# A change to a kernel

A Trainium2 kernel in raw Bass. Each change is traced through the code before it is run; then its result is given, and at the end why.

## The inputs

From the reference program:

~~~python
kernel_name = 'mk_gps_d2_gnn_r8_344d21'
~~~

The reference program's inputs, by name, type and shape:

~~~text
x: float32 [1250, 1024]
src: int32 [21250]
dst: int32 [21250]
L0_gnn_rms_w: float32 [1024]
L0_gnn_W_down: float32 [1024, 256]
L0_gnn_Wl: float32 [256, 256]
L0_gnn_Wr: float32 [256, 256]
L0_gnn_att: float32 [4, 64]
L0_gnn_W_up: float32 [256, 1024]
L0_mix_Wq: float32 [1024, 1024]
L0_mix_bq: float32 [1024]
L0_mix_Wk: float32 [1024, 1024]
L0_mix_bk: float32 [1024]
L0_mix_Wv: float32 [1024, 1024]
L0_mix_bv: float32 [1024]
L0_mix_Wo: float32 [1024, 1024]
L0_mix_bo: float32 [1024]
L0_ffn_gate_w: float32 [1024, 8]
L0_ffn_w1: float32 [8, 1024, 512]
L0_ffn_w2: float32 [8, 512, 1024]
L1_gnn_W_self0: float32 [1024, 1024]
L1_gnn_W_neigh0: float32 [1024, 1024]
L1_gnn_b0: float32 [1024]
L1_gnn_W_self1: float32 [1024, 1024]
L1_gnn_W_neigh1: float32 [1024, 1024]
L1_gnn_b1: float32 [1024]
L1_mix_w_qkv: float32 [1024, 3072]
L1_mix_w_o: float32 [1024, 1024]
L1_ffn_Wg: float32 [1024, 8]
L1_ffn_W1: float32 [8, 1024, 256]
L1_ffn_W2: float32 [8, 256, 1024]
~~~

## The kernel

This version passes the check below. Parts that the changes do not touch are left out, as marked.

~~~python
import math
import concourse.bass as bass
from concourse import mybir
from contextlib import ExitStack
F32 = mybir.dt.float32
F32R = mybir.dt.float32r
BF16 = mybir.dt.bfloat16
F16 = mybir.dt.float16
I32 = mybir.dt.int32
U32 = mybir.dt.uint32
ALU = mybir.AluOpType
ACT = mybir.ActivationFunctionType
AX = mybir.AxisListType
N = 1250
D = 1024
P = 128
R = 125
T = N // R
KD = D // P
# ... lines 20 to 31 left out
class Link:
    def __init__(self, eng, sem, base=0):
        self.eng, self.sem, self.base, self.count = eng, sem, base, 0
# ... lines 35 to 38 left out
class Phase:
    def __init__(self, nc, name):
        self.nc, self.name, self.ctx, self.held = nc, name, ExitStack(), []
# ... lines 42 to 48 left out
    def sb(self, name, shape, dt):
        return self.ctx.enter_context(self.nc.sbuf_tensor(f"{self.name}_{name}", shape, dt))
    def ps(self, name, shape, dt=F32):
        return self.ctx.enter_context(self.nc.psum_tensor(f"{self.name}_{name}", shape, dt))
    def sem(self, name):
        self.held.append(self.nc.alloc_semaphore(f"{self.name}_{name}"))
        return self.held[-1]
    def sems(self, name, n):
        return [self.sem(f"{name}{i}") for i in range(n)]
# ... lines 58 to 68 left out
class Fill:
    def __init__(self, ph, scores):
        self.hole = ph.sb("hole", [R, HOLE], F32)
        self.s_fill = ph.sem("filled")
        to = scores.rearrange("(t p s) h -> t p (s h)", p=R, s=N)
        self.left = [to[t][:, a * N:(a + 1) * N].rearrange("p (i c) -> p i c", c=HOLE)
                     for t in range(T) for a in range(HEADS)]
        self.count = LANDED * len(self.left)
# ... lines 77 to 80 left out
def norm_phase(nc, name, src, act_hi, act_lo, ident, dst=None, rms=None, normalize=True, load=None, counts=None):
    with Phase(nc, name) as ph:
# ... lines 83 to 91 left out
        s_x = ph.sems("x_in", 2)
        s_var, s_dev, s_y = ph.sem("var"), ph.sem("dev"), ph.sem("y")
        s_tr, s_hi, s_lo = ph.sem("tr"), ph.sem("hi"), ph.sem("lo")
        s_out = ph.sems("out", 2)
# ... lines 96 to 98 left out
        with nc.Block() as block:
            @block.sync
            def _(sp):
# ... lines 102 to 110 left out
                ahead = 6 if dst is not None else T
# ... lines 112 to 131 left out
            def _(dve):
# ... lines 133 to 159 left out
                def remainder(i):
                    for h in range(2):
                        dve.wait_ge(s_hi, 2 * i + h + 1)
                        for b in range(2):
                            cols = slice(4 * b, 4 * b + 4)
                            at = bass.ds(2 * R * i + R * h, R)
# ... lines 166 to 233 left out
HID = 256
HEADS = 4
HD = HID // HEADS
# ... lines 237 to 249 left out
DEEP = 3
# ... lines 251 to 255 left out
KH = HID // P
XW = HD + 2
ROW = HID + HEADS
SLOPE = 0.2
def mm3(pe, out, lhs, rhs, first, last):
    pe.matmul(out, lhs[0], rhs[0], start=first, stop=False)
# ... lines 262 to 272 stand in the diff
        rms_w, w_down, wl, wr, att = self.sources
        sp.dma_start(self.wd[:, :, :], w_down.rearrange("(k p) n -> p k n", p=P)).then_inc(self.s_w, 16)
        sp.dma_start(self.gain[:, :], rms_w.rearrange("(k p) -> p k", p=P),
                     allow_slow_non_contiguous=True).then_inc(self.s_w, 16)
        for j, w in enumerate((wl, wr)):
            sp.dma_start(self.wlr[:, :, j * HID:(j + 1) * HID], w.rearrange("(k p) n -> p k n", p=P)).then_inc(self.s_wlr, 16)
        sp.dma_start(self.attb[:, :], att.rearrange("(o h) d -> o (h d)", o=1).to_broadcast([P, HID])).then_inc(self.s_att, 16)
def gat_project_phase(nc, act_hi, act_lo, rms, weights, xl, xr, loops, fill):
    with Phase(nc, "proj") as ph:
        wd, gain, wlr, attb = weights.wd, weights.gain, weights.wlr, weights.attb
        s_w, s_wlr, s_att = weights.s_w, weights.s_wlr, weights.s_att
        wd_hi, wd_lo = (ph.sb(f"wd_{s}", [P, KD, HID], F32R) for s in ("hi", "lo"))
        wlr_hi, wlr_lo = (ph.sb(f"wlr_{s}", [P, KH, 2 * HID], F32R) for s in ("hi", "lo"))
        d_hi, d_lo = (ph.sb(f"down_{s}", [P, KH, N], F32R) for s in ("hi", "lo"))
        out = ph.sb("out", [R, 2, 2, ROW], F32)
        self_ = ph.sb("self", [R, ROW], F32)
        slope = wd[:, 0:4, :].rearrange("p (k j) n -> p k (j n)", k=KH)
        lin = ph.sb("lin", [P, KH, 2 * HEADS], F32)
        lin_hi, lin_lo = (ph.sb(f"lin_{s}", [P, KH, 2 * HEADS], F32R) for s in ("hi", "lo"))
# ... lines 292 to 298 left out
        s_xm, s_xo, s_st = ph.sem("xm"), ph.sem("xo"), ph.sems("st", 2)
        units = [(m, c) for m in range(KH) for c in range(len(CHUNKS))]
        with nc.Block() as block:
# ... lines 302 to 311 left out
            def _(dve):
                dve.wait_ge(s_w, 32)
                for k in range(KD):
                    dve.tensor_scalar(wd[:, k, :], wd[:, k, :], gain[:, k:k + 1], None, ALU.mult).then_inc(s_gain, 1)
# ... lines 316 to 323 left out
                dve.tensor_tensor(wd[:, 0:4, :],
                                  wlr[:, :, :].rearrange("p k (j n) -> p (k j) n", j=2),
                                  attb[:, :].unsqueeze(1).to_broadcast([P, 2 * KH, HID]), ALU.mult).then_inc(s_lin, 1)
# ... lines 327 to 349 left out
            def _(act):
                act.wait_ge(s_gain, KD)
                act.activation(wd_hi[:, :, :], wd[:, :, :], ACT.Copy).then_inc(s_whi, 1)
                act.wait_ge(s_wlr, 32)
                act.activation(wlr_hi[:, :, :], wlr[:, :, :], ACT.Copy).then_inc(s_whi, 1)
# ... lines 355 to 395 left out
class Edges:
    def __init__(self, ph, src, dst, att, xl, xr, scores, loops):
        self.src, self.dst, self.att, self.xl, self.xr = src, dst, att, xl, xr
        self.scores, self.loops, self.fill = scores, loops, None
        self.idx = ph.sb("idx", [P, 3, ET], I32)
        self.gl = ph.sb("gl", [P, RING, EB, ROW], F32)
        self.gr = ph.sb("gr", [P, RING, EB, ROW], F32)
        self.attb = ph.sb("attb", [P, HID], F32)
        self.e = ph.sb("e", [P, ET, HEADS], F32)
        self.s_idx, self.s_att, self.s_cell = ph.sem("idx"), ph.sem("att"), ph.sem("cell")
        self.s_e, self.s_sc = ph.sem("e"), ph.sem("sc")
        self.s_g, self.s_link = ph.sems("g", RING), ph.sem("link")
# ... lines 408 to 431 left out
    def at(self, j, k):
        return bass.IndirectOffsetOnAxis(ap=self.idx[:, j, k:k + 1].bitcast(U32), axis=0)
    def gather(self, pool, b, j):
# ... lines 435 to 437 left out
        for row, (buf, x) in enumerate(((self.gl, self.xl), (self.gr, self.xr))):
            pool.indirect_dma_start(buf[:, slot, j, :], None, x, self.at(row, EB * b + j)).then_inc(self.s_g[slot], 16)
    def scatter(self, pool, b, j):
# ... lines 441 to 444 left out
        pool.indirect_dma_start(self.scores, self.at(2, k), self.e[:, k, :], None).then_inc(self.s_sc, 16)
# ... lines 446 to 478 left out
class EdgeTurns:
    def __init__(self, edges, dve, first):
        self.edges, self.dve, self.u = edges, dve, first
    def left(self):
        return self.u < BATCHES
    def step(self):
# ... lines 485 to 494 left out
        dve.tensor_tensor(score, score, gl[:, :, HID:], ALU.add).then_inc(e.s_e, 1)
# ... lines 496 to 499 left out
class Counts:
    def __init__(self, ph, src, dst, ident, edges, fill):
        self.src, self.dst, self.ident, self.edges, self.fill = src, dst, ident, edges, fill
        self.rows_i = ph.sb("rows_i", [PAIRS, 2, 2 * R], I32)
        self.rows = ph.sb("rows", [PAIRS, 2, 2 * R], F32)
        self.ends = ph.sb("ends", [R, 2, 2, 2 * PAIRS], F32)
        self.local = ph.sb("local", [R, T, 2, 2 * PAIRS], F32)
        self.lim = ph.sb("lim", [PAIRS, 2], F32)
        self.lim_diag = ph.sb("lim_diag", [PAIRS, 2, PAIRS], F32)
        self.ones = ph.sb("ones", [PAIRS, T], F32)
        self.one = ph.sb("one", [R, 1], F32)
        self.first = ph.sb("first", [T, 2], F32)
        self.tile_i = ph.sb("tile_i", [T, 1], I32)
        self.group_i = ph.sb("group_i", [T, GROUPS, HOTS_DEEP // 2], I32)
        self.group = ph.sb("group", [T, GROUPS, HOTS_DEEP // 2], F32)
        self.out_of = ph.sb("out_of", [T, 2, PAIRS], F32)
        self.before = ph.sb("before", [T, T], F32)
        self.span = ph.sb("span", [T, 4], F32)
        self.span_i = ph.sb("span_i", [T, 4], I32)
        self.node_i = ph.sb("node_i", [R, N], I32)
        self.node = ph.sb("node", [R, N], F16)
        self.nil = ph.sb("nil", [R, N], BF16)
        self.pm = ph.ps("pm", [P, 2, BANK])
        self.s_rows, self.s_f, self.s_tr, self.s_ends = ph.sem("rows"), ph.sem("f"), ph.sem("tr"), ph.sem("ends")
        self.s_iota, self.s_link, self.s_lim, self.s_pl = ph.sem("iota"), ph.sem("link"), ph.sem("lim"), ph.sem("pl")
        self.s_num, self.s_base, self.s_span = ph.sem("num"), ph.sem("base"), ph.sem("span")
        self.s_nil, self.s_const, self.s_local = ph.sem("nil"), ph.sem("const"), ph.sem("local")
    def load(self, sp):
        for j, a in enumerate((self.src, self.dst)):
            sp.dma_start(self.rows_i[:, j, :], a.rearrange("(q e) -> q e", e=2 * R)).then_inc(self.s_rows, 16)
        self.edges.sync(sp)
# ... lines 531 to 541 left out
    def vector(self, dve):
# ... lines 543 to 582 left out
        self.edges.vector(dve)
    def tensor(self, pe):
        pm, rows, ones, span, before = self.pm, self.rows, self.ones, self.span, self.before
# ... lines 586 to 595 left out
                            start=True, stop=True)
        ins.then_inc(self.s_pl, 1)
        pe.wait_ge(self.s_num, 1)
        pe.matmul(pm[0:T, 1, 2 * PAIRS:2 * PAIRS + 1], before[:, :], span[:, 2:3], start=True, stop=True) \
          .then_inc(self.s_base, 1)
# ... lines 601 to 607 stand in the diff
        hot_s = ph.sb("hot_s", [R, TURN, N], BF16)
        hot_d = ph.sb("hot_d", [R, TURN, R], BF16)
        off = ph.sb("off", [R, TURN, R], F32)
        a_sb = ph.sb("a_sb", [R, 2, N], F32)
# ... lines 612 to 614 left out
        s_over, s_heavy = ph.sem("over"), ph.sem("heavy")
        pa = ph.ps("pa", [R, 3, BANK])
        pt = ph.ps("pt", [R, 3, BANK])
        s_hot, s_used, s_a, s_cp = ph.sem("hot"), ph.sem("used"), ph.sem("a"), ph.sem("cp")
        s_at, s_sb, s_st, s_link = ph.sem("at"), ph.sem("sb"), ph.sem("st"), ph.sem("link")
        s_off, s_row = ph.sem("off"), ph.sem("row")
        with nc.Block() as block:
# ... lines 622 to 627 stand in the diff
                sp.wait_ge(s_st, LANDED * T)
            @block.gpsimd
            def _(pool):
                edges.gpsimd(pool, 0, COUNT_BATCHES)
            @block.vector
            def _(dve):
                link = Link(dve, s_link)
                dve.wait_ge(counts.s_span, 1)
                dve.wait_ge(counts.s_local, T)
                todo = edges.turns(dve, 0)
# ... lines 638 to 648 left out
                link(dve.tensor_reduce(deg_inv[:, :], deg[:, :, :], AX.X, ALU.add))
                link(dve.tensor_reduce(over[:, :], deg_inv[:, :], AX.X, ALU.max))
                dve.tensor_scalar(over[:, :], over[:, :], EXACT, None, ALU.is_gt).then_inc(s_over, 1)
                link(dve.tensor_scalar(deg_inv[:, :], deg_inv[:, :], 1.0, None, ALU.max))
                link(dve.reciprocal(deg_inv[:, :], deg_inv[:, :]))
                dve.wait_ge(s_heavy, 1)
                link(dve.tensor_scalar(heavy[:, :], pm[0:1, 0, 0:1], 1.0, None, ALU.min))
            @block.scalar
            def _(act):
# ... lines 658 to 671 left out
                act.wait_ge(counts.s_span, 1)
                act.wait_ge(counts.s_local, T)
                act.wait_ge(counts.s_const, 4)
# ... lines 675 to 700 left out
            def _(pe):
                pe.sem_inc(s_used, TURN)
                pe.wait_ge(counts.s_nil, 1)
                pe.wait_ge(counts.s_span, 1)
# ... lines 705 to 735 left out
class GateTile:
    COLS = HEADS * XW
    def __init__(self, ph, rows, dst, gate_w, prob, ident, pt, po):
        self.rows, self.prob, self.ident, self.pt, self.po = rows, prob, ident, pt, po
        self.dst = dst.rearrange("(t p) c -> t p c", p=R)
        self.gate_w = gate_w
        self.y = ph.sb("y", [R, 2, D], F32)
        self.act = [ph.sb(f"act_{s}", [P, 2, KD, R], F32R) for s in ("hi", "lo")]
        self.gate = ph.sb("gate", [P, KD, E_N], F32)
        self.parts = ph.sb("gate_parts", [P, KD, 2, E_N], F32R)
        self.stats = ph.sb("stats", [R, 2, 6], F32)
        self.mv = ph.sb("mv", [R, 2], F32)
        self.var, self.half, self.rstd, self.power = (ph.sb(x, [R, 1], F32) for x in ("var", "half", "rstd", "power"))
        self.s_gate, self.s_ghi, self.s_glo = ph.sem("gate"), ph.sem("ghi"), ph.sem("glo")
        self.s_link, self.s_power, self.s_var, self.s_dev = ph.sem("norm_link"), ph.sem("power"), ph.sem("var"), ph.sem("dev")
        self.s_y, self.s_tr, self.s_hi, self.s_lo = ph.sem("y"), ph.sem("turned"), ph.sem("turned_hi"), ph.sem("turned_lo")
        self.s_mm, self.s_out, self.s_prob = ph.sem("scored"), ph.sems("y_out", 2), ph.sem("prob")
    def load(self, sp):
        sp.dma_start(self.gate[:, :, :], self.gate_w.rearrange("(k p) e -> p k e", p=P)).then_inc(self.s_gate, 16)
# ... lines 755 to 760 left out
    def rounded_gate(self, act):
        act.wait_ge(self.s_gate, 16)
        act.activation(self.parts[:, :, 0, :], self.gate[:, :, :], ACT.Copy).then_inc(self.s_ghi, 1)
# ... lines 764 to 796 left out
    def turn(self, pe, n, r):
# ... lines 798 to 805 left out
    def part(self, s, n, r):
        return self.act[s][:, n % 2, 2 * r:2 * r + 2, :].rearrange("p k r -> p (k r)")
    def rounded(self, act, n, r):
# ... lines 809 to 811 left out
        act.activation(self.part(0, n, r), self.turned(4 * n + r), ACT.Copy).then_inc(self.s_hi, 1)
# ... lines 813 to 832 left out
def gat_phase(nc, scores, at, xl, ident, w_up, bias, part, dst, normed, gate_w, prob_out):
    with Phase(nc, "gat") as ph:
# ... lines 835 to 838 left out
        top = ph.sb("top", [R, DEEP, HEADS], F32)
# ... lines 840 to 844 left out
        raw = ph.sb("raw", [P, KH, D], F32)
        up = [ph.sb(f"up_{s}", [P, KH, D], F32R) for s in ("hi", "lo")]
        bb = ph.sb("bias", [R, D], F32)
# ... lines 848 to 854 left out
        s_sc, s_cnt, s_loop, s_top = ph.sems("sc", DEEP), ph.sems("cnt", DEEP), ph.sem("loop"), ph.sem("top")
        s_p, s_pt, s_w, s_o = ph.sem("p"), ph.sem("pt"), ph.sem("w"), ph.sem("o")
        s_res, s_rt, s_hi, s_lo, s_link = ph.sem("res"), ph.sem("rt"), ph.sem("hi"), ph.sem("lo"), ph.sem("link")
        s_raw, s_uhi, s_ulo, s_bias = ph.sem("raw"), ph.sem("uhi"), ph.sem("ulo"), ph.sem("bias")
        s_rows, s_biased, s_up, s_add, s_st = ph.sems("rows", ROWS), ph.sem("biased"), ph.sem("up"), ph.sem("add"), ph.sems("st", ROWS)
# ... lines 860 to 865 left out
        with nc.Block() as block:
            @block.sync
            def _(sp):
# ... lines 869 to 884 left out
                sp.dma_start(raw[:, :, :], w_up.rearrange("(k p) n -> p k n", p=P)).then_inc(s_raw, 16)
# ... lines 886 to 906 left out
            def _(pool):
# ... lines 908 to 915 left out
                pool.wait_ge(s_bias, LANDED)
# ... lines 917 to 1026 left out
            def _(act):
                def exp(t, a):
# ... lines 1029 to 1031 left out
                    act.activation(prob[:, a % 2, :], sc[:, t % DEEP, :, a], ACT.Exp, bias=top[:, t % DEEP, a:a + 1]).then_inc(s_p, 1)
# ... lines 1033 to 1048 left out
                for t in range(T + 3):
# ... lines 1050 to 1060 left out
                    if t == 0:
                        act.wait_ge(s_raw, 16)
                        act.activation(up[0][:, :, :], raw[:, :, :], ACT.Copy).then_inc(s_uhi, 1)
# ... lines 1064 to 1149 left out
PAIR = 2 * HD
SLABS = D // PAIR
NC = len(CHUNKS)
QW = CHUNKS[0][1]
WCHUNKS = 6
# ... lines 1155 to 1161 stand in the diff
        for t in range(T):
            flat += [(g - 1, "n", t)] if g and t < NC else []
            flat += [(g, "kv", t)]
        flat += [(g, "q", 1), (g, "q", 2)]
        flat += [(g, "w", c) for c in W_ORDER[:2] if g + 1 < SLABS] + [(g, "pair", 0)]
        flat += [(g, "w", c) for c in W_ORDER[2:] if g + 1 < SLABS]
    flat += [(SLABS - 1, "n", j) for j in range(NC)]
    units = [("q", 0)] + [("kv", t) for t in range(T)] + [("q", 1), ("q", 2)]
# ... lines 1170 to 1176 stand in the diff
        q = [ph.sb(f"q_{s}", [P, N], F32R) for s in ("hi", "lo")]
        y, num = output.y, output.num
        neg = ph.sb("neg", [P, 2, QW], F32)
        ex = ph.sb("ex", [P, 2, QW], F32)
        sums_f = ph.sb("sums_f", [P, 2 * PAIR], F32)
        sums = [ph.sb(f"sums_{s}", [P, 2 * PAIR], F32R) for s in ("hi", "lo")]
        one = ph.sb("one", [R, PAIR], F32)
        eps = ph.sb("eps", [P, 1], F32)
        if has_y:
            bias_q = ph.sb("bias_q", [P, SLABS], F32)
            bias_less = ph.sb("bias_less", [P, SLABS], F32)
            bias_more = ph.sb("bias_more", [P, SLABS], F32)
# ... lines 1189 to 1195 stand in the diff
        s_neg, s_less, s_rec = ph.sem("neg"), ph.sem("less"), ph.sem("rec")
        s_st, s_one, s_zero, s_both = ph.sems("st", NC), ph.sem("one"), ph.sem("zero"), ph.sem("both")
        def unit(g, kind, j):
            return NU * g + units.index((kind, j))
        def w_at(g, c):
            return WCHUNKS * g + W_ORDER.index(c) + 1
        def width(kind, j):
            return (R, 2 * PAIR) if kind == "kv" else (P, CHUNKS[j][1])
        def w_part(c):
            if c >= 4:
                return [x[:, 4 * (c - 4):4 * (c - 4) + 4, :] for x in w_q]
            if flip:
                return [x[:, 4 * (c % 2):4 * (c % 2) + 4, (c // 2) * PAIR:(c // 2 + 1) * PAIR] for x in w_kv]
            return [x[:, 2 * c:2 * c + 2, :] for x in w_kv]
        def w_raw(c, b):
            if flip:
                return bank[b][:, :].rearrange("p (k n) -> p k n", n=PAIR)
            return raw[:, BANK * c:BANK * c + BANK].rearrange("p (k n) -> p k n", n=PAIR if c >= 4 else 2 * PAIR)
        at, used = {}, []
        for s in flat:
            if s[1] == "pair" or (s[1] == "w" and not flip):
                continue
            for x in [s, (s[0], "d", s[2])] if s[1] == "n" else [s]:
                at[x] = (len(used) % BANKS, used[-BANKS] if len(used) >= BANKS else None)
                used.append(x)
        def bank_of(s):
            return at.get(s, (0,))[0]
        with nc.Block() as block:
            @block.sync
            def _(sp):
                def load(g):
                    cols = slice(g * PAIR, (g + 1) * PAIR)
                    for j, m in ((2, wq), (0, wk), (1, wv)):
                        if flip:
                            if g:
                                sp.wait_ge(s_w, w_at(g - 1, 2 * j + 1))
                            sp.dma_start(raw[:, j * D:(j + 1) * D], m[cols, :]).then_inc(s_raw[j], 16)
                            continue
                        if g and j != 1:
                            sp.wait_ge(s_wlo, w_at(g - 1, 5 if j == 2 else 3))
                        to = raw[:, 2 * D:].rearrange("p (k n) -> p k n", n=PAIR) if j == 2 else \
                            raw[:, 0:2 * D].rearrange("p (k n) -> p k n", n=2 * PAIR)[:, :, j * PAIR:(j + 1) * PAIR]
                        sp.dma_start(to, m[:, cols].rearrange("(k p) n -> p k n", p=P)).then_inc(s_raw[j], 16)
                def bias(g):
                    if g:
                        sp.wait_ge(s_y, T * g)
# ... lines 1242 to 1248 stand in the diff
                    bias(0)
                load(1)
                for g in range(SLABS):
                    if g:
                        for j, (o, n) in enumerate(CHUNKS):
                            sp.wait_ge(s_num, NC * (g - 1) + j + 1)
                            sp.dma_start(mixt[(g - 1) * P:g * P, o:o + n], num[:, o:o + n]).then_inc(s_st[j], 16)
                    if has_y and g + 1 < SLABS:
                        bias(g + 1)
                    if g + 2 < SLABS:
                        load(g + 2)
                    if g == SLABS - 1:
                        output.load(sp, 0)
                for j in range(NC):
                    sp.wait_ge(s_st[j], 16 * (SLABS - 1))
                output.load_parts(sp, mixt)
            @block.gpsimd
            def _(pool):
# ... lines 1267 to 1269 left out
                if edges is not None:
                    edges.gpsimd(pool, COUNT_BATCHES, MIX_END)
            @block.vector
            def _(dve):
                def room(U):
                    if U >= 3:
                        dve.wait_ge(s_lo, U - 2)
                def start(g, kind, j):
                    if kind == "kv" and has_y:
                        U = unit(g, kind, j)
                        if j == 0:
                            dve.wait_ge(s_bias, 32 * g + 32)
# ... lines 1282 to 1285 left out
                def middle(g, kind, j):
# ... lines 1287 to 1314 left out
                    elif kind == "n":
                        o, n = CHUNKS[j]
                        if g == SLABS - 1:
                            dve.wait_ge(s_n, NC * g + j + 1)
                            dve.tensor_copy(output.last[:, o:o + n], bank[bank_of((g, "n", j))][:, 0:n]).then_inc(s_num, 1)
# ... lines 1320 to 1322 left out
                def finish(g, kind, j):
                    if kind in ("kv", "q"):
# ... lines 1325 to 1333 left out
                        else:
                            dve.tensor_tensor(kv[1][:, j, 0:PAIR], y[0:R, U % 3, 0:PAIR],
                                              kv[0][:, j, 0:PAIR].bitcast(F32), ALU.subtract)
                            dve.tensor_tensor(kv[1][:, j, PAIR:n], bank[bank_of((g, kind, j))][0:R, PAIR:n],
                                              kv[0][:, j, PAIR:n].bitcast(F32), ALU.subtract).then_inc(s_lo, 1)
# ... lines 1339 to 1350 left out
                if has_y:
                    dve.wait_ge(s_bq, 16)
# ... lines 1353 to 1370 left out
            def _(act):
                def start(g, kind, j):
# ... lines 1373 to 1394 left out
                    elif kind == "w":
                        if flip:
                            act.wait_ge(s_w, w_at(g + 1, j))
                        else:
                            if g >= 0:
                                act.wait_ge(s_kv if j < 4 else s_q, (T if j < 4 else NC) * (g + 1))
                            for x in ((0, 1) if j < 4 else (2,)):
                                act.wait_ge(s_raw[x], 16 * g + 32)
# ... lines 1403 to 1439 left out
            def _(pe):
# ... lines 1441 to 1454 left out
                for g, kind, j in flat:
# ... lines 1456 to 1475 left out
                    elif kind == "w" and flip:
                        if j % 2 == 0:
                            pe.wait_ge(s_raw[j // 2], 16 * g + 32)
# ... lines 1479 to 1500 left out
class Turned:
    RINGS, HALVES = 4, 3
    def __init__(self, ph, src, act_hi, act_lo, ident, room, wide, s_room, s_done):
        self.rows, self.act_hi, self.act_lo, self.ident = src.rearrange("(t p) c -> t p c", p=R), act_hi, act_lo, ident
        self.room, self.wide, self.s_room, self.s_done = room, wide, s_room, s_done
        self.s_in = ph.sems("turn_in", self.RINGS)
        self.s_tr, self.s_hi, self.s_lo = ph.sem("turned"), ph.sem("turned_hi"), ph.sem("turned_lo")
    def tile(self, t):
        return self.room[t % self.RINGS][0:R, 0:D]
    def load(self, sp, t):
        if t >= self.RINGS:
            sp.wait_ge(self.s_tr, 2 * (t - self.RINGS) + 2)
        else:
            sp.wait_ge(self.s_room, KD)
        move_rows(sp, self.tile(t), self.rows[t], self.s_in[t % self.RINGS])
    def tensor(self, pe, t):
        pe.wait_ge(self.s_in[t % self.RINGS], LANDED * (t // self.RINGS + 1))
        for h in range(2):
# ... lines 1519 to 1521 left out
            for k in range(4):
                at = (4 * h + k) * P
                ins = pe.transpose(self.wide[v % self.HALVES][:, k * R:(k + 1) * R], self.tile(t)[:, at:at + P],
                                   self.ident[0:R, 0:R])
            ins.then_inc(self.s_tr, 1)
    def scalar(self, act, t):
        act.wait_ge(self.s_done, (NSLAB - 1) * T + t + 1)
        for h in range(2):
            v = 2 * t + h
            act.wait_ge(self.s_tr, v + 1)
            act.activation(self.act_hi[:, 4 * h:4 * h + 4, t * R:(t + 1) * R],
                           self.wide[v % self.HALVES][:, 0:4 * R].rearrange("p (k r) -> p k r", k=4), ACT.Copy) \
               .then_inc(self.s_hi, 1)
    def vector(self, dve, t):
        for h in range(2):
            v, cols = 2 * t + h, (slice(4 * h, 4 * h + 4), slice(t * R, (t + 1) * R))
            dve.wait_ge(self.s_hi, v + 1)
# ... lines 1539 to 1544 stand in the diff
        self.parts = [ph.sb(f"part{i}", [P, N], F32) for i in range(ahead)]
        self.s_parts = ph.sems("part", ahead)
        self.y, self.num = ph.sb("y", [P, 3, QW], F32), ph.sb("num", [P, N], F32)
        self.last, self.below = self.y[:, :, :].rearrange("p a n -> p (a n)")[:, 0:N], self.num
        self.raw = ph.sb("raw", [P, 2 * D], F32)
        self.s_raw = ph.sem("raw")
    def load(self, sp, g):
        cols = slice(g * SLAB, (g + 1) * SLAB)
        if self.flip:
            to, slab = self.raw[:, :].rearrange("p (i k) -> p i k", i=2), self.wo[cols, :].rearrange("(i p) k -> p i k", p=P)
        else:
            to, slab = self.raw[:, :].rearrange("p (k n) -> p k n", n=SLAB), self.wo[:, cols].rearrange("(k p) n -> p k n", p=P)
        sp.dma_start(to, slab).then_inc(self.s_raw, 16)
# ... lines 1558 to 1570 stand in the diff
        bank = [ph.ps(f"bank{b}", [P, BANK]) for b in range(HALF)]
        wide = [ph.ps(f"wide{b}", [P, BANK]) for b in range(NC)]
        s_part = output.s_parts + [ph.sem(f"part{i}") for i in range(output.ahead, DEEP)]
        s_phi, s_plo, s_nil, s_rec, s_quot = ph.sem("phi"), ph.sem("plo"), ph.sem("nil"), ph.sem("rec"), ph.sem("quot")
        s_w, s_whi, s_wlo = ph.sem("w"), ph.sem("whi"), ph.sem("wlo")
        s_res, s_mm, s_out, s_st = ph.sems("res", 2), ph.sem("mm"), ph.sem("out"), ph.sems("st", 2)
        turned = Turned(ph, turn, act_hi, act_lo, ident, part, wide, s_plo, s_mm) if turn is not None else None
        def whole_part(k):
            return part[k % DEEP][:, :] if k < KD - 1 else output.last
        def chunk(c, h):
            if flip:
# ... lines 1582 to 1584 left out
            return raw[:, c * BANK:(c + 1) * BANK].rearrange("p (k n) -> p k n", n=SLAB), \
# ... lines 1586 to 1590 left out
        with nc.Block() as block:
            @block.sync
            def _(sp):
                def slab(g):
                    if flip:
# ... lines 1596 to 1598 left out
                    output.load(sp, g)
# ... lines 1600 to 1604 left out
                for k in range(output.ahead, KD - 1):
                    if k >= DEEP:
                        sp.wait_ge(s_plo, k - DEEP + 1)
                    sp.dma_start(part[k % DEEP][:, :], mixt[k * P:(k + 1) * P, :]).then_inc(s_part[k % DEEP], 16)
# ... lines 1609 to 1636 left out
            def _(dve):
# ... lines 1638 to 1641 left out
                def quotient(j):
                    o, n = CHUNKS[j]
                    dve.reciprocal(output.below[:, o:o + n], output.below[:, o:o + n]).then_inc(s_rec, 1)
# ... lines 1645 to 1682 left out
            def _(act):
                def split(g, c):
                    if flip:
                        act.wait_ge(s_w, WC * g + c + 1)
                    else:
                        act.wait_ge(s_raw, 16 * (g + 1))
# ... lines 1689 to 1694 left out
                for k in range(KD):
# ... lines 1696 to 1699 left out
                    act.activation(act_hi[:, k, :], whole_part(k), ACT.Copy).then_inc(s_phi, 1)
# ... lines 1701 to 1707 left out
            def _(pe):
                def transpose(g, c):
                    pe.wait_ge(s_raw, 16 * (g + 1))
# ... lines 1711 to 1716 left out
                    for k in range(4):
                        at = i * D + (4 * half + k) * P
# ... lines 1719 to 1785 left out
    top = ph.sb("gtop", [R, T], F32)
# ... lines 1787 to 1800 left out
class GateColumns:
    def __init__(self, ph, gate_w, prob, score, wide, turned, ident):
        self.gate_w, self.prob, self.score, self.wide, self.turned, self.ident = gate_w, prob, score, wide, turned, ident
        self.gate = ph.sb("gate", [P, KD, E_N], F32)
        self.parts = ph.sb("gate_parts", [P, KD, 2, E_N], F32R)
        self.s_g, self.s_ghi, self.s_glo, self.s_mm = ph.sem("g_in"), ph.sem("g_hi"), ph.sem("g_lo"), ph.sem("g_mm")
        self.s_score, self.s_turned, self.s_prob = ph.sem("g_score"), ph.sem("g_turned"), ph.sem("g_prob")
    def load(self, sp):
        sp.dma_start(self.gate[:, :, :], self.gate_w.rearrange("(k p) e -> p k e", p=P)).then_inc(self.s_g, 16)
    def rounded(self, act):
        act.wait_ge(self.s_g, 16)
        act.activation(self.parts[:, :, 0, :], self.gate[:, :, :], ACT.Copy).then_inc(self.s_ghi, 1)
# ... lines 1813 to 1829 left out
    def turn(self, pe, first, end):
# ... lines 1831 to 1948 left out
class ExpertWeights:
    def __init__(self, ph, w1, w2):
        self.raw = ph.sb("raw", [P, 2, KD * H0], F32)
        self.s_raw = ph.sems("raw", 2)
        self.from_ = [lambda e: w1[e].rearrange("(k p) h -> p k h", p=P), lambda e: w2[e].rearrange("(k p) d -> p k d", p=P)]
        self.wide = (H0, D)
    def load(self, sp, e, j):
        sp.dma_start(self.raw[:, j, :].rearrange("p (k n) -> p k n", n=self.wide[j]), self.from_[j](e)).then_inc(self.s_raw[j], 16)
def choose_phase(nc, prob, chosen, share, weights):
    with Phase(nc, "choose") as ph:
        s_prob, g_vector = softmax_steps(ph, prob)
        picked, before, p_pool, p_tensor, p_vector = pick_steps(ph, nc, prob, s_prob, CAP0)
# ... lines 1961 to 1972 left out
        s_iota, s_mask, s_place, s_at = ph.sem("iota"), ph.sem("mask"), ph.sem("place"), ph.sem("at")
# ... lines 1974 to 2039 left out
def expert_phase(nc, y, chosen, share, weights, ident, dst):
    with Phase(nc, "expert") as ph:
# ... lines 2042 to 2045 left out
        raw, s_raw = weights.raw, weights.s_raw
# ... lines 2047 to 2051 left out
        s_rows = ph.sems("rows", 2)
# ... lines 2053 to 2055 left out
        s_o, s_out, s_add, s_turn = ph.sem("o"), ph.sem("out"), ph.sem("add"), ph.sem("turn")
# ... lines 2057 to 2059 left out
        with nc.Block() as block:
# ... lines 2061 to 2128 left out
            def _(act):
                def split(e):
                    act.wait_ge(s_raw[0], 16 * e + 16)
                    act.activation(a[0][:, :, :].rearrange("p k h -> p (k h)"), raw[:, 0, :], ACT.Copy).then_inc(s_ahi, 1)
# ... lines 2133 to 2135 left out
                def expert(e, last=False):
                    act.wait_ge(s_raw[1], 16 * e + 16)
                    act.activation(b[0][:, :, :].rearrange("p k d -> p (k d)"), raw[:, 1, :], ACT.Copy).then_inc(s_bhi, 1)
# ... lines 2139 to 2160 left out
            def _(pe):
                def transpose(e, h, turn, k):
                    if k == 0:
                        pe.wait_ge(s_rows[h], 16 * LIST * turn)
# ... lines 2165 to 2204 left out
class Normed:
    XS, YS = 4, 2
    def __init__(self, ph, x, y, pt, src, dst, act_hi, act_lo, ident, cols):
        self.x, self.y, self.pt, self.act_hi, self.act_lo, self.ident, self.cols = x, y, pt, act_hi, act_lo, ident, cols
        self.src, self.dst = (a.rearrange("(t p) c -> t p c", p=R) if a is not None else None for a in (src, dst))
        self.stats = ph.sb("stats", [R, 2, 6], F32)
        self.mv = ph.sb("mv", [R, 2], F32)
        self.var = ph.sb("var", [R, 1], F32)
        self.half = ph.sb("half", [R, 1], F32)
        self.rstd = ph.sb("rstd", [R, 1], F32)
        self.s_x, self.s_link, self.s_y = ph.sems("x_in", self.XS), ph.sem("norm_link"), ph.sem("y")
        self.s_var, self.s_dev = ph.sem("var"), ph.sem("dev")
        self.s_tr, self.s_hi, self.s_lo = ph.sem("turned"), ph.sem("turned_hi"), ph.sem("turned_lo")
        self.s_out = ph.sems("y_out", self.YS)
    def load(self, sp, t):
        if t >= self.XS:
            sp.wait_ge(self.s_y, t - self.XS + 1)
        move_rows(sp, self.x[t % self.XS][:, 0:self.cols], self.src[t][:, 0:self.cols], self.s_x[t % self.XS])
# ... lines 2223 to 2274 left out
class SageSlabs:
    def __init__(self, ph, name, raw, w_neigh, w_self):
        self.raw, self.both = raw, (w_neigh, w_self)
        self.s_raw = ph.sem(name)
    def load(self, sp, s=0):
        cols = slice(s // 2 * SLAB, (s // 2 + 1) * SLAB)
        sp.dma_start(self.raw[:, :, :], self.both[s % 2][:, cols].rearrange("(k p) n -> p k n", p=P)).then_inc(self.s_raw, 16)
def sage_phase(nc, name, act_hi, act_lo, at, deg_inv, heavy, slabs, bias, resid, dst, ident, fresh=None, normed=None, gate=None):
    with Phase(nc, name) as ph:
        cnt = ph.sb("cnt", [R, T, T, R], F32R)
        raw, s_raw = slabs.raw, slabs.s_raw
        with ExitStack() as early:
# ... lines 2287 to 2289 left out
            if gate is not None:
                score = early.enter_context(nc.sbuf_tensor(f"{name}_score_t", [2 * E_N, N], F32))
# ... lines 2292 to 2296 left out
        bb = ph.sb("bias", [R, D], F32)
        own = ph.sb("own", [R, 2, SLAB], F32)
        out = ph.sb("out", [R, 2, SLAB], F32) if resid is None else own
        with ExitStack() as early:
            room = early if normed is not None else ph.ctx
            w_neigh = [room.enter_context(nc.sbuf_tensor(f"{name}_wn_{s}", [P, KD, SLAB], F32R)) for s in ("hi", "lo")]
# ... lines 2303 to 2308 left out
        s_cnt, s_bias, s_whi, s_wlo = ph.sem("cnt"), ph.sem("bias"), ph.sem("whi"), ph.sem("wlo")
        s_zm, s_zhi, s_zlo = ph.sem("zm"), ph.sem("zhi"), ph.sem("zlo")
        s_add, s_sum, s_own, s_agg = ph.sems("add", 2), ph.sem("sum"), ph.sem("own"), ph.sem("agg")
        s_part, s_tot, s_out, s_st = ph.sem("part"), ph.sem("tot"), ph.sem("out"), ph.sems("st", 2)
# ... lines 2313 to 2337 left out
        with nc.Block() as block:
# ... lines 2339 to 2400 left out
            def _(pool):
                if resid is not None:
                    pool.wait_ge(s_bias, LANDED)
# ... lines 2404 to 2409 left out
            def _(dve):
# ... lines 2411 to 2432 left out
                dve.wait_ge(s_bias, LANDED)
# ... lines 2434 to 2484 left out
            def _(act):
                def split(s):
                    act.wait_ge(s_raw, 16 * (s + 1))
                    act.activation(w[s % 2][0][:, :, :], raw[:, :, :], ACT.Copy).then_inc(s_whi, 1)
# ... lines 2489 to 2622 left out
        before = ph.sb("before", [E_N, E_N], F32)
# ... lines 2624 to 2731 left out
class BlockStart:
    DEEP = 4
    def __init__(self, ph, w1, w2):
        self.weights = (w1, H1), (w2, D)
        self.now = ph.sb("now", [P, BLOCKS, 2], F32)
        self.rows = ph.sb("rows", [P, self.DEEP, D], F32)
        self.keep = ph.sb("keep", [P, self.DEEP, D], F32)
        self.raw = ph.sb("raw", [P, 2, 2, KD * H1], F32)
        self.s_now, self.s_raw, self.s_zero = ph.sem("now"), ph.sems("raw", 2), ph.sem("zero")
# ... lines 2741 to 2743 left out
    def load(self, sp, j, e, slot):
        m, width = self.weights[j]
        sp.dma_start(self.raw[:, bass.ds(slot, 1), j, :].rearrange("p s (k n) -> p (s k) n", n=width),
                     m[bass.ds(e, 1)].rearrange("e (k p) n -> p (e k) n", p=P)).then_inc(self.s_raw[j], 16)
    def first_weights(self, sp, plan):
        e = sp.value_load(plan[0:1, 0, 0:1], min_val=0, max_val=E_N - 1)
        slot = sp.value_load(plan[0:1, 3, 0:1], min_val=0, max_val=1)
        for j in range(2):
            sp.sem_inc(self.s_raw[j], 16)
# ... lines 2753 to 2755 left out
def block_phase(nc, y, x, plan, begin, ident, dst):
    DEEP = BlockStart.DEEP
    now, rows, keep, raw, s_now, s_raw = begin.now, begin.rows, begin.keep, begin.raw, begin.s_now, begin.s_raw
    with Phase(nc, "block") as ph:
# ... lines 2760 to 2768 left out
        s_rows, s_keep = ph.sems("rows", DEEP), ph.sems("keep", DEEP)
        s_whi, s_wlo = ph.sems("whi", 2), ph.sems("wlo", 2)
        s_tr, s_thi, s_tlo = ph.sem("tr"), ph.sem("thi"), ph.sem("tlo")
        s_h, s_gelu, s_ht, s_hhi, s_hlo = ph.sem("h"), ph.sem("gelu"), ph.sem("ht"), ph.sem("hhi"), ph.sem("hlo")
        s_o, s_out, s_st = ph.sem("o"), ph.sem("out"), ph.sems("st", 2)
# ... lines 2774 to 2777 left out
        with nc.Block() as block:
            @block.sync
            def _(sp):
                def load(n, so_far):
                    e = sp.value_load(plan[0:1, 0, n:n + 1], min_val=0, max_val=E_N - 1)
                    slot = sp.value_load(plan[0:1, 3, n:n + 1], min_val=0, max_val=1)
                    for j in range(2):
                        sp.wait_ge(s_raw[j], 16 * so_far)
                        sp.wait_ge(s_wlo[j], so_far)
                        begin.load(sp, j, e, slot)
# ... lines 2788 to 2819 left out
            def _(act):
                plans = {}
                def weights(n, j):
# ... lines 2823 to 2826 left out
                    with act.If(other == 1):
                        if n >= 2:
                            act.wait_ge((s_h, s_o)[j], n - 1)
                        act.wait_ge(s_raw[j], 16 * so_far + 16)
                        act.activation(w[0][:, slot, j, :].rearrange("p s n -> p (s n)"),
                                       raw[:, slot, j, :].rearrange("p s n -> p (s n)"), ACT.Copy).then_inc(s_whi[j], 1)
# ... lines 2833 to 2859 left out
            def _(dve):
                plans = {}
                def weights(n, j):
# ... lines 2863 to 2870 left out
                def turned(n):
                    dve.wait_ge(s_thi, n + 1)
                    for c in range(2):
                        part = [v[:, n % 2, 4 * c:4 * c + 4, :].rearrange("p k r -> p (k r)") for v in t_]
# ... lines 2875 to 2903 left out
            def _(pe):
                def flip(n):
# ... lines 2906 to 2914 left out
                def weights(n, j):
# ... lines 2916 to 2953 left out
def gps_kernel(nc, x, src, dst, rms_w, w_down, wl, wr, att, w_up, wq, bq, wk, bk, wv, bv, wo, bo,
# ... lines 2955 to 2958 left out
    scores, at = dram("scores", (N * N, HEADS)), dram("at", (T, R, T, R))
    xl, xr = dram("xl", (N, ROW)), dram("xr", (N, ROW))
    mixt = [dram(f"mixt{i}", (D, N)) for i in range(2)]
    xs = [dram(f"x{i}", (N, D)) for i in range(2)]
    y = [dram(f"y{i}", (N, D)) for i in range(2)]
    hidden, resid, part = (dram(x, (N, D)) for x in ("hidden", "resid", "part"))
    slots = dram("slots", (BLOCKS * P, 2))
    with Phase(nc, "all") as keep:
        ident = keep.sb("ident", [P, P], F32)
        deg_inv = keep.sb("deg_inv", [R, T], F32)
        heavy = keep.sb("heavy", [1, 1], I32)
# ... lines 2970 to 2972 left out
        with Phase(nc, "ffn0") as ffn0:
            chosen = ffn0.sb("chosen", [CAPR, LIST, E_N], I32)
            share = ffn0.sb("share", [CAPR, LIST, E_N], F32)
            with Phase(nc, "layer0") as layer:
                act = activations(layer)
# ... lines 2978 to 2997 stand in the diff
            choose_phase(nc, prob, chosen, share, weights)
            expert_phase(nc, y[0], chosen, share, weights, ident, xs[0])
        with Phase(nc, "ffn1") as ffn1:
            prob = ffn1.sb("prob", [R, T, E_N], F32)
            with Phase(nc, "layer1") as layer:
# ... lines 3003 to 3005 left out
                sage_phase(nc, "sage0", *act, at, deg_inv, heavy, slabs[0], b0, None, hidden, ident, fresh=xs[0])
                with Phase(nc, "sums1") as sums:
                    output = OutputSlabs(sums, w_o, False, 4)
                    mix_phase(nc, "mix1", *act, w_qkv[:, 0:D], w_qkv[:, D:2 * D], w_qkv[:, 2 * D:3 * D], None, 0.0, False,
                              ident, mixt[1], output)
                    output_phase(nc, "out1", *act, mixt[1], output, ident, xs[0], resid,
                                 turn=hidden, load=slabs[1].load)
                sage_phase(nc, "sage1", *act, at, deg_inv, heavy, slabs[1], b1, resid, xs[1], ident, normed=y[1], gate=(gate1_w, prob))
# ... lines 3014 to 3016 left out
_INS = ['x', 'src', 'dst', 'L0_gnn_rms_w', 'L0_gnn_W_down', 'L0_gnn_Wl', 'L0_gnn_Wr', 'L0_gnn_att', 'L0_gnn_W_up',
# ... lines 3018 to 3040 left out
~~~

## The check

Each version is built for the chip and then run in the instruction-level simulator with its race detector on. The run must end, and the outputs must be finite and agree with the reference within bounds. A version can fail by a data race, a semaphore race, a deadlock, NaN or inf, wrong values, a read of memory that it has not written, or a refusal by the build. The simulator fills memory that was never written with NaN and refuses most reads of bytes that still belong to an earlier tile. The race detector takes semaphore waits and drains, with what follows from them, as order. Queue order serves between TensorE's matmuls and transposes, except in the row-tile case below; on another engine it does not order a compute instruction's write after an earlier compute instruction's read, whatever the distance. It also counts as data races, when nothing orders them, two engines on one PSUM bank and 32-partition quadrant, reads included; two matmuls from different row tiles of one tiling mode into one bank and quadrant; and two Pool instructions in which different Q7 cores both read or both write the same 16 partitions, the cores being counted from each operand's start partition. A wait on an engine's compute instruction covers its earlier compute instructions. Most reads of SBUF or PSUM bytes last written under another tensor's name are refused, padding included.

## Change 1, to the kernel above

~~~diff
--- before.py
+++ after.py
@@ -262,11 +262,11 @@
     pe.matmul(out, lhs[0], rhs[1], start=False, stop=False)
     return pe.matmul(out, lhs[1], rhs[0], start=False, stop=last)
 class GatWeights:
-    def __init__(self, ph, rms_w, w_down, wl, wr, att):
+    def __init__(self, ph, rms_w, w_down, wl, wr, att, room):
         self.sources = rms_w, w_down, wl, wr, att
-        self.wd = ph.sb("wd", [P, KD, HID], F32)
+        self.wd = room[:, 0:KD * HID].rearrange("p (k n) -> p k n", n=HID)
         self.gain = ph.sb("gain", [P, KD], F32)
-        self.wlr = ph.sb("wlr", [P, KH, 2 * HID], F32)
+        self.wlr = room[:, KD * HID:KD * HID + 2 * KH * HID].rearrange("p (k n) -> p k n", n=2 * HID)
         self.attb = ph.sb("attb", [P, HID], F32)
         self.s_w, self.s_wlr, self.s_att = ph.sem("w"), ph.sem("wlr"), ph.sem("att")
     def load(self, sp):
@@ -601,7 +601,7 @@
     def spans(self, eng, t):
         return [eng.value_load(self.span_i[t:t + 1, c:c + 1], min_val=lo, max_val=hi)
                 for c, lo, hi in ((0, 0, GROUPS - 2), (2, 2, GROUPS), (3, 0, T * GROUPS))]
-def count_phase(nc, ident, at, deg_inv, heavy, counts, edges):
+def count_phase(nc, ident, at, deg_inv, heavy, counts, edges, begun):
     spans, node, local, ends, nil, pm = counts.spans, counts.node, counts.local, counts.ends, counts.nil, counts.pm
     TURN = HOTS_DEEP
     with Phase(nc, "count") as ph:
@@ -622,6 +622,7 @@
             @block.sync
             def _(sp):
                 counts.fill.issue(sp, len(counts.fill.left))
+                begun.load(sp)
                 for t in range(T):
                     sp.wait_ge(s_sb, t + 1)
                     move_rows(sp, at[t], a_tr, s_st)
@@ -1155,7 +1156,7 @@
 EDGE_AFTER = (("q", 0), ("kv", 2), ("kv", 5), ("kv", 8), ("q", 1), ("pair", 0))
 W_ORDER = (4, 5, 0, 1, 2, 3)
 BANKS = 7
-def mix_phase(nc, name, act_hi, act_lo, wq, wk, wv, biases, sum_eps, flip, ident, mixt, output, edges=None):
+def mix_phase(nc, name, act_hi, act_lo, wq, wk, wv, biases, sum_eps, flip, ident, mixt, output, edges=None, begun=None):
     flat = [(-1, "w", c) for c in W_ORDER]
     for g in range(SLABS):
         flat += [(g, "q", 0)]
@@ -1170,7 +1171,7 @@
     NU = len(units)
     has_y = biases is not None
     with Phase(nc, name) as ph:
-        raw = ph.sb("raw", [P, 3 * D], F32)
+        raw = ph.sb("raw", [P, 3 * D], F32) if begun is None else begun.raw
         w_kv = [ph.sb(f"wkv_{s}", [P, KD, 2 * PAIR], F32R) for s in ("hi", "lo")]
         w_q = [ph.sb(f"wq_{s}", [P, KD, PAIR], F32R) for s in ("hi", "lo")]
         kv = [ph.sb(f"kv_{s}", [R, T + 1, 2 * PAIR], F32R) for s in ("hi", "lo")]
@@ -1189,7 +1190,8 @@
             bias_kv = ph.sb("bias_kv", [R, 2 * PAIR], F32)
         bank = [ph.ps(f"bank{b}", [P, BANK]) for b in range(BANKS)]
         pkv = ph.ps("pkv", [P, BANK])
-        s_raw, s_bias, s_bq = ph.sems("raw", 3), ph.sem("bias"), ph.sem("bq")
+        s_raw = ph.sems("raw", 3) if begun is None else begun.s_raw
+        s_bias, s_bq = ph.sem("bias"), ph.sem("bq")
         s_kv, s_q, s_n, s_w, s_pair = (ph.sem(x) for x in ("kv", "q", "n", "w", "pair"))
         s_exp, s_hi, s_whi, s_num, s_shi = (ph.sem(x) for x in ("exp", "hi", "whi", "num", "shi"))
         s_y, s_val, s_lo, s_wlo, s_sum, s_slo = (ph.sem(x) for x in ("y", "val", "lo", "wlo", "sum", "slo"))
@@ -1242,7 +1244,8 @@
                     for j, b in enumerate(biases[1:]):
                         sp.dma_start(bias_kv[:, j * PAIR:(j + 1) * PAIR], b[g * PAIR:(g + 1) * PAIR]
                                      .rearrange("(o n) -> o n", o=1).to_broadcast([R, PAIR])).then_inc(s_bias, 16)
-                load(0)
+                if begun is None:
+                    load(0)
                 if has_y:
                     sp.dma_start(bias_q[:, :], biases[0].rearrange("(k p) -> p k", p=P),
                                  allow_slow_non_contiguous=True).then_inc(s_bq, 16)
@@ -1539,6 +1542,15 @@
             dve.tensor_tensor(self.act_lo[:, cols[0], cols[1]],
                               self.wide[v % self.HALVES][:, 0:4 * R].rearrange("p (k r) -> p k r", k=4),
                               self.act_hi[:, cols[0], cols[1]].bitcast(F32), ALU.subtract).then_inc(self.s_lo, 1)
+class MixStart:
+    def __init__(self, ph, wq, wk, wv):
+        self.sources = wq, wk, wv
+        self.raw = ph.sb("raw", [P, 3 * D], F32)
+        self.s_raw = ph.sems("raw", 3)
+    def load(self, sp):
+        wq, wk, wv = self.sources
+        for j, m in ((2, wq), (0, wk), (1, wv)):
+            sp.dma_start(self.raw[:, j * D:(j + 1) * D], m[0:PAIR, :]).then_inc(self.s_raw[j], 16)
 class OutputSlabs:
     def __init__(self, ph, wo, flip, ahead):
         self.wo, self.flip, self.ahead = wo, flip, ahead
@@ -1558,13 +1570,14 @@
     def load_parts(self, sp, mixt):
         for k in range(self.ahead):
             sp.dma_start(self.parts[k][:, :], mixt[k * P:(k + 1) * P, :]).then_inc(self.s_parts[k], 16)
-def output_phase(nc, name, act_hi, act_lo, mixt, output, ident, resid, dst, edges=None, turn=None, load=None):
+def output_phase(nc, name, act_hi, act_lo, mixt, output, ident, resid, dst, edges=None, turn=None, load=None, room=None):
     WC = 4
     DEEP = 4
     HALF = T // 2
     flip, raw, s_raw = output.flip, output.raw, output.s_raw
     with Phase(nc, name) as ph:
-        part = output.parts + [ph.sb(f"part{i}", [P, N], F32) for i in range(output.ahead, DEEP)]
+        part = output.parts + ([room[:, 0:N], room[:, N:2 * N]] if room is not None else [])
+        part += [ph.sb(f"part{i}", [P, N], F32) for i in range(len(part), DEEP)]
         w = [[ph.sb(f"w{h}_{s}", [P, KD, SLAB], F32R) for s in ("hi", "lo")] for h in range(2)]
         res = ph.sb("res", [R, 2, T, SLAB], F32)
         nil = ph.sb("nil", [P, BANK], BF16)
@@ -2978,20 +2991,21 @@
                 loops = layer.sb("loops", [R, T, HEADS], F32)
                 with Phase(nc, "edge") as edge:
                     edges = Edges(edge, src, dst, att, xl, xr, scores, loops)
+                    begun = MixStart(edge, wq, wk, wv)
                     with Phase(nc, "targets") as targets:
                         edges.fill = fill = Fill(targets, scores)
                         counts = Counts(targets, src, dst, ident, edges, fill)
                         with Phase(nc, "front") as front:
                             rms = front.sb("rms", [R, T], F32)
-                            weights = GatWeights(front, rms_w, w_down, wl, wr, att)
+                            weights = GatWeights(front, rms_w, w_down, wl, wr, att, begun.raw)
                             constants_phase(nc, ident, fill.hole)
                             norm_phase(nc, "norm0", x, *act, ident, rms=rms, load=weights.load, counts=counts)
                             gat_project_phase(nc, *act, rms, weights, xl, xr, loops, fill)
-                        count_phase(nc, ident, at, deg_inv, heavy, counts, edges)
+                        count_phase(nc, ident, at, deg_inv, heavy, counts, edges, begun)
                     with Phase(nc, "sums0") as sums:
                         output = OutputSlabs(sums, wo, True, 0)
-                        mix_phase(nc, "mix0", *act, wq, wk, wv, [bq, bk, bv], 1e-6, True, ident, mixt[0], output, edges)
-                        output_phase(nc, "out0", *act, mixt[0], output, ident, x, part, edges)
+                        mix_phase(nc, "mix0", *act, wq, wk, wv, [bq, bk, bv], 1e-6, True, ident, mixt[0], output, edges, begun)
+                        output_phase(nc, "out0", *act, mixt[0], output, ident, x, part, edges, room=begun.raw)
             prob = ffn0.sb("prob", [R, T, E_N], F32)
             gat_phase(nc, scores, at, xl, ident, w_up, bo, part, xs[0], y[0], gate0_w, prob)
             weights = ExpertWeights(ffn0, w1_0, w2_0)
~~~

### Trace

1. The diff, hunk by hunk.
   - `GatWeights` takes `room`; `wd` becomes columns 0:2048 of it and `wlr` columns 2048:3072. No tensors of its own for these two.
   - `count_phase` takes `begun`; its SP block calls `begun.load(sp)` after `counts.fill.issue`.
   - `mix_phase` takes `begun`; `raw` and the three `s_raw` come from it, and `load(0)` is skipped when it is given.
   - New class `MixStart`: `raw` [P, 3*D] F32, three semaphores, and a load of three 128-row slabs.
   - `output_phase` takes `room`; two of its four `part` buffers become `room[:, 0:N]` and `room[:, N:2 * N]`.
   - `gps_kernel` builds `begun` in phase `edge` and passes it to the front weights, count, mix0 and out0.

2. Shapes in `GatWeights`. KD*HID = 8*256 = 2048 and 2*KH*HID = 2*2*256 = 1024, so the end is 3072 = 3*D. The two views are disjoint and fill `raw` exactly. `wd` is [128, 8, 256] and `wlr` is [128, 2, 512], the old shapes. Are the later views still legal on a view? `slope = wd[:, 0:4, :].rearrange("p (k j) n -> p k (j n)", k=KH)` merges j (step 256) with n (count 256, step 1), which is contiguous. `wlr[:, :, :].rearrange("p k (j n) -> p (k j) n", j=2)` has k step 512 and j step 256 with count 2, so it merges. Partitions still come from dim 0 with one row step, as the Trainium skill's SBUF page requires. All starts are multiples of 4 bytes. Closed.

3. Who writes `wd` and `wlr` before the first read? `weights.load` is passed to `norm_phase` and issues the DMAs: 16+16 on `s_w`, 16+16 on `s_wlr`. DVE opens with `dve.wait_ge(s_w, 32)`, ACT waits `s_gain` KD and then `s_wlr` 32. The counts are full totals (32 of 32), so two DMAs sharing one semaphore cannot be mistaken for one. Writers and readers all name `edge_raw`. Nothing touches `edge_raw` earlier, since `constants_phase` and the norm receive no handle to it except through `load`.

4. Can the new load in count overwrite the weights while proj still reads them? In count, SP issues `sp.dma_start(self.raw[:, j * D:(j + 1) * D], m[0:PAIR, :])` for j = 2, 0, 1, after `fill.issue`. The proj readers are ACT (`wd_hi`, `wlr_hi`), DVE (gain, remainders, slope) and whichever reader uses `slope`; they all sit inside proj's `with nc.Block()`. Count's SP instruction sits in the next Block. The kernel already relies on a Block's end as the order between engines when one phase's SBUF is handed to the next phase: proj's tensors are freed and count's allocated over them with no semaphore shared. The same boundary lies between these reads and the new writes. The DMAs that filled `wd` and `wlr` have landed too, because proj waits for their full counts. Closed by that boundary.

5. Are the count-phase DMA's lifetime and neighbours sound? `raw` and `s_raw` belong to `edge`, whose context encloses targets, sums0, mix0 and out0, so leaving count or `targets` neither frees the buffer nor the semaphores. On SP the next instruction is `sp.wait_ge(s_sb, t + 1)`; the new lines add three issues and no wait, so no cycle can form. Nothing in count reads or writes `raw`: edge gathers go to `gl` and `gr`, fill reads `hole`.

6. First slab in mix0. PE walks `flat` starting with (-1, "w", 4): `pe.wait_ge(s_raw[j // 2], 16 * g + 32)` = `s_raw[2]` ≥ 16. Then c = 0 gives `s_raw[0]` ≥ 16, and c = 2 gives `s_raw[1]` ≥ 16. `MixStart.load` increments index 2 for wq, 0 for wk, 1 for wv, in the same layout as the flip branch `raw[:, j * D:(j + 1) * D] <- m[cols, :]` with cols 0:128 at g = 0. So each reaches 16 with the right data.

7. Later slabs. `load(1)` waits `s_w` ≥ `w_at(0, 2j+1)`: j=2 gives c=5, index 1, value 2; j=0 gives c=1, index 3, value 4; j=1 gives c=3, value 6. The (-1,"w",c) units are exactly values 1 to 6, so both halves of a slab are consumed before it is overwritten. Then `s_raw[j]` goes 16 to 32, met by PE at g=0 (wait 32). Middle g=3: wait 80 = 5 loads, slabs 0 to 4. Last: slab 7 makes 128; PE at g=6 waits 128. Could the 16 be met by another increment? The second DMA on each semaphore is issued only after the `s_w` wait, which follows PE's wait on the first. No semaphore race. With `begun` None (mix1) the code is the old one, its `load(0)` retained.

8. out0's `part`. `output.parts` is [] (ahead 0); the list gains `room[:, 0:1250]` and `room[:, 1250:2500]`, 2500 ≤ 3072. `range(len(part), DEEP)` = 2, 3, so names part2 and part3. The `+=` acts on a fresh list, so `output.parts` is not changed. `s_part` still has four semaphores, from `range(output.ahead, DEEP)` = 0..3. k = 0 loads `room[:, 0:N]` and k = 4 waits `s_plo` ≥ 1 before reusing it; k = 6 uses part2 after `s_plo` ≥ 3. Readers `part[k % DEEP][:, :]` work on a view, and the bytes are last written as `edge_raw` by out0's own DMA. Previous users of those bytes are PE's mix0 transposes, behind mix0's Block end; slab 7's loads were waited for. `turn` is None here, so `Turned` never takes these rooms. In out1, ahead is 4, room None, range(4, 4) is empty: unchanged.

9. Space. Front: -8 KiB -4 KiB +12 KiB = 0. mix0: 0, since 12 KiB only moved. out0: 12288 - 2*5000 = +2288 bytes. count: +12288 bytes, for `raw` was not live there. HOTS_DEEP, HOLE, RING, EB and lines 612 to 614 are left out, so neither total can be formed. Three more semaphores are held from front to count, and in out0, out of the 256 on the core, of which some are reserved.

10. Names: `edge_raw` and `edge_raw0..2` meet no printed name in phase `edge` (tensors `idx`, `gl`, `gr`, `attb`, `e`; semaphores `idx`, `att`, `cell`, `e`, `sc`, `link` and the numbered `g`). `PAIR` is module level and defined before use.

11. Weighing. No printed line yields a fault. The riskiest new access is count's DMA over the projection weights, closed by the Block boundary between proj and count; the remaining doubt is the 12 KiB added in count, whose total is not on the page. The forecast is that the version builds and passes.

Verdict before the run: it passes the check (chance of passing: 84 in 100).

### Result

The version passed the check. It also gave the right result on a Trainium2 chip.

## Why change 1 passed

A near version was refused by the build:

~~~text
AssertionError: ran out of SBUF while allocating tensor norm0_y (dt.float32[125, 2, 1024]); need 8192B, have 352B (base=228992, top=229344)
  line 3050, in kernel: gps_kernel(nc, *args)
  line 3001, in gps_kernel: norm_phase(nc, "norm0", x, *act, ident, rms=rms, load=weights.load, counts=counts)
  line 84, in norm_phase: y = ph.sb("y", [R, 2, D], F32)
  line 50, in sb: return self.ctx.enter_context(self.nc.sbuf_tensor(f"{self.name}_{name}", shape, dt))
~~~

From that version to this one (the hunks that bear on the fault; 3 others are left out):

~~~diff
--- before.py
+++ after.py
@@ -263,9 +263,9 @@
     return pe.matmul(out, lhs[1], rhs[0], start=False, stop=last)
 class GatWeights:
-    def __init__(self, ph, rms_w, w_down, wl, wr, att):
+    def __init__(self, ph, rms_w, w_down, wl, wr, att, room):
         self.sources = rms_w, w_down, wl, wr, att
-        self.wd = ph.sb("wd", [P, KD, HID], F32)
+        self.wd = room[:, 0:KD * HID].rearrange("p (k n) -> p k n", n=HID)
         self.gain = ph.sb("gain", [P, KD], F32)
-        self.wlr = ph.sb("wlr", [P, KH, 2 * HID], F32)
+        self.wlr = room[:, KD * HID:KD * HID + 2 * KH * HID].rearrange("p (k n) -> p k n", n=2 * HID)
         self.attb = ph.sb("attb", [P, HID], F32)
         self.s_w, self.s_wlr, self.s_att = ph.sem("w"), ph.sem("wlr"), ph.sem("att")
@@ -2997,5 +2998,5 @@
                         with Phase(nc, "front") as front:
                             rms = front.sb("rms", [R, T], F32)
-                            weights = GatWeights(front, rms_w, w_down, wl, wr, att)
+                            weights = GatWeights(front, rms_w, w_down, wl, wr, att, begun.raw)
                             constants_phase(nc, ident, fill.hole)
                             norm_phase(nc, "norm0", x, *act, ident, rms=rms, load=weights.load, counts=counts)
~~~

The riskiest place is SBUF space at norm0. `MixStart` adds `self.raw = ph.sb("raw", [P, 3 * D], F32)`, 12288 B per partition, in `edge`, so it is live while `front` allocates.

The near version kept `wd` (8*256*4 = 8192 B) and `wlr` (2*512*4 = 4096 B) as tensors of their own. Its build stopped at `norm0_y`: 8192 B needed, 352 B left, so 7840 B short.

This version makes them views of `room`, and the call passes `begun.raw`. That returns 12288 B before `norm0_y`; the front is back at its old total. The rule, that every live tensor must fit, comes from the message. Count's growth of 12288 B and out0's of 2288 B fit, as the passing build shows.

The sharing is sound because the uses are separate in time. `weights.load` fills `raw` for the projection, whose DVE and ACT wait for the full 32 on `s_w` and `s_wlr`. Only the later count Block calls `begun.load(sp)`, after the projection's Block has ended. mix0 then skips `load(0)`, PE waits for 16 on each `s_raw`, and `load(1)` waits `s_w` of 2, 4 and 6 before it overwrites a slab.

The trace in hindsight. The forecast was right. Step 9 decided it: the front's growth is -8 -4 +12 = 0 KiB, and the near version's message shows that this balance was needed, since without it `norm0_y` lacked 7840 B. Steps 4, 6 and 7 close the reuse of the bytes and the first slab.



Step 9 left the count total open because `HOLE`, `RING` and lines of that phase are left out; the passing build settles that it fits. Step 4 rests on the Block end ordering one phase's reads before the next phase's DMA, whose code is not printed; the clean race check agrees with it.

To carry over. When a prefetch buffer moves to an outer phase, add its bytes to every inner phase that now overlaps it, and where an inner phase borrows that buffer to pay for it, check that an earlier borrower's last reads end before the prefetch is issued, and that a later borrower's first write follows the last read of the prefetched data.
